# Lag of the window adds in the GpSimd edge pass, and lag of the second step in the VectorE node passes

A Trainium2 kernel in raw Bass, reviewed for correctness before it was run.

## The reference

~~~python
import numpy as np
import jax
import jax.numpy as jnp
def _softmax(x, axis=-1):
    return jax.nn.softmax(x, axis=axis)
def _gelu(x):
    return jax.nn.gelu(x, approximate=True)
def _silu(x):
    return jax.nn.silu(x)
def _sigmoid(x):
    return jax.nn.sigmoid(x)
def _layernorm(x, axis=-1, eps=1e-05):
    m = jnp.mean(x, axis=axis, keepdims=True)
    v = jnp.var(x, axis=axis, keepdims=True)
    return (x - m) / jnp.sqrt(v + eps)
def _scatter_add(tgt, idx, src, axis=0):
    return tgt.at[idx].add(src)
def _segment_sum(src, seg, n):
    return jax.ops.segment_sum(src, seg, n)
kernel_name = 'mk_gnn_preln_d1_gnn_r8_573406'
def setup_inputs(seed: int=0):
    np.random.seed(seed)
    _w = jnp.asarray
    def _rec_inputs():
        import jax
        import jax.numpy as jnp
        _gk = jax.random.key(seed)
        x = -0.000202 + 1 * jax.random.normal(jax.random.fold_in(_gk, 1), (6250, 128), jnp.float32)
        src = jax.random.randint(jax.random.fold_in(_gk, 2), (200000,), 0, 6250, jnp.int32)
        dst = jnp.minimum((6250 * jax.random.uniform(jax.random.fold_in(_gk, 3), (200000,)) ** 2.0).astype(jnp.int32), 49999)
        _o = jnp.argsort(dst, stable=True)
        src = src[_o]
        dst = dst[_o]
        edge_attr_128 = -5.16925e-05 + 1.00005 * jax.random.normal(jax.random.fold_in(_gk, 12), (200000, 128), jnp.float32)
        return (x, src, dst, edge_attr_128)
    x, src, dst, edge_attr_128 = _rec_inputs()
    def _L0_gnn_setup():
        import jax, jax.numpy as jnp
        import numpy as np
        C = 128
        N_NODES = 6250
        N_EDGES = 100000
        BN_EPS = 1e-05
        def batchnorm(h, w, b):
            mu = jnp.mean(h, axis=0)
            var = jnp.mean((h - mu) ** 2, axis=0)
            return (h - mu) * jax.lax.rsqrt(var + BN_EPS) * w + b
        key = jax.random.key(seed)
        ks = jax.random.split(key, 10)
        lim1 = 1.0 / np.sqrt(2 * C)
        lim2 = 1.0 / np.sqrt(2 * C)
        return {'x': jax.random.normal(ks[0], (N_NODES, C), dtype=jnp.float32), 'edge_index': jax.random.randint(ks[1], (2, N_EDGES), 0, N_NODES), 'edge_attr': jax.random.normal(ks[2], (N_EDGES, C), dtype=jnp.float32), 'u': jax.random.normal(ks[3], (256, C), dtype=jnp.float32), 'batch': jax.random.randint(ks[4], (N_NODES,), 0, 256), 'w1': jax.random.uniform(ks[5], (C, 2 * C), jnp.float32, -lim1, lim1), 'b1': jax.random.uniform(ks[6], (C,), jnp.float32, -lim1, lim1), 'bn1_w': jnp.ones((C,), jnp.float32), 'bn1_b': jnp.zeros((C,), jnp.float32), 'w2': jax.random.uniform(ks[7], (C, 2 * C), jnp.float32, -lim2, lim2), 'b2': jax.random.uniform(ks[8], (C,), jnp.float32, -lim2, lim2), 'bn2_w': jnp.ones((C,), jnp.float32), 'bn2_b': jnp.zeros((C,), jnp.float32)}
    _L0_gnn_all = _L0_gnn_setup()
    _L0_gnn_in = {k: v for k, v in _L0_gnn_all.items() if k in ('u', 'w1', 'b1', 'bn1_w', 'bn1_b', 'w2', 'b2', 'bn2_w', 'bn2_b')}
    del _L0_gnn_all
    return {'x': x, 'src': src, 'dst': dst, 'edge_attr_128': edge_attr_128, 'L0_gnn_u': _L0_gnn_in['u'], 'L0_gnn_w1': _L0_gnn_in['w1'], 'L0_gnn_b1': _L0_gnn_in['b1'], 'L0_gnn_bn1_w': _L0_gnn_in['bn1_w'], 'L0_gnn_bn1_b': _L0_gnn_in['bn1_b'], 'L0_gnn_w2': _L0_gnn_in['w2'], 'L0_gnn_b2': _L0_gnn_in['b2'], 'L0_gnn_bn2_w': _L0_gnn_in['bn2_w'], 'L0_gnn_bn2_b': _L0_gnn_in['bn2_b']}
def reference(x, src, dst, edge_attr_128, L0_gnn_u, L0_gnn_w1, L0_gnn_b1, L0_gnn_bn1_w, L0_gnn_bn1_b, L0_gnn_w2, L0_gnn_b2, L0_gnn_bn2_w, L0_gnn_bn2_b):
    import jax
    import jax.numpy as jnp
    def _L0_gnn_ref(x, edge_index, edge_attr, u, batch, w1, b1, bn1_w, bn1_b, w2, b2, bn2_w, bn2_b):
        import jax, jax.numpy as jnp
        import numpy as np
        C = 128
        N_NODES = 6250
        N_EDGES = 100000
        BN_EPS = 1e-05
        def batchnorm(h, w, b):
            mu = jnp.mean(h, axis=0)
            var = jnp.mean((h - mu) ** 2, axis=0)
            return (h - mu) * jax.lax.rsqrt(var + BN_EPS) * w + b
        row, col = (edge_index[0], edge_index[1])
        n = x.shape[0]
        h = jnp.concatenate([x[row], edge_attr], axis=1)
        h = h @ w1.T + b1
        h = jax.nn.elu(batchnorm(h, bn1_w, bn1_b))
        s = jax.ops.segment_sum(h, col, num_segments=n)
        cnt = jax.ops.segment_sum(jnp.ones((h.shape[0],), h.dtype), col, num_segments=n)
        agg = s / jnp.maximum(cnt, 1.0)[:, None]
        out = jnp.concatenate([x, agg], axis=1) @ w2.T + b2
        return jax.nn.elu(batchnorm(out, bn2_w, bn2_b))
    edge_index = jnp.stack([src, dst])
    batch0 = jnp.zeros((6250,), jnp.int32)
    h = jnp.maximum(_layernorm(x, axis=-1), 0.0)
    x = x + _L0_gnn_ref(h, edge_index, edge_attr_128, L0_gnn_u, batch0, L0_gnn_w1, L0_gnn_b1, L0_gnn_bn1_w, L0_gnn_bn1_b, L0_gnn_w2, L0_gnn_b2, L0_gnn_bn2_w, L0_gnn_bn2_b)
    return x
_drawn_inputs = setup_inputs
def setup_inputs(seed=0):
    import zlib
    import numpy as np
    out = dict(_drawn_inputs(seed))
    spreads = {'L0_gnn_bn1_w': (1.0, 0.586),
     'L0_gnn_bn1_b': (0.0, 0.8),
     'L0_gnn_bn2_w': (1.0, 0.2),
     'L0_gnn_bn2_b': (0.0, 0.1)}
    factors = {'L0_gnn_b1': 8.0, 'L0_gnn_b2': 8.0}
    for name, (base, spread) in spreads.items():
        noise = np.random.default_rng([zlib.crc32(name.encode()), seed]).standard_normal(out[name].shape)
        drawn = base * np.exp(spread * noise) if base else spread * noise
        out[name] = jnp.asarray(drawn.astype(out[name].dtype))
    for name, factor in factors.items():
        out[name] = (out[name] * factor).astype(out[name].dtype)
    return out
~~~

## The kernel before

This version passed the check below.

Parts that the change does not touch are left out, as marked.

~~~python
from contextlib import ExitStack
import concourse.bass as bass
from concourse import mybir
F32 = mybir.dt.float32
BF16 = mybir.dt.bfloat16
I32 = mybir.dt.int32
U32 = mybir.dt.uint32
ALU = mybir.AluOpType
ACT = mybir.ActivationFunctionType
AX_X = mybir.AxisListType.X
ds = bass.ds
P = 128
K = 4
GE = P * K
U = 12
H = 3
CU = U // H
EB = 6
NPS = 3
PU = U // 2
WIN = 48
HALF = 64
BANK = 512
LN_EPS = 1e-5
BN_EPS = 1e-5
LT = 7
def wait(eng, sem, value):
    if isinstance(value, int) and value <= 0:
        return
    eng.wait_ge(sem, value)
def norm(it, s, unroll):
    return it + s // unroll, s % unroll
def exists(it):
    return not (isinstance(it, int) and it < 0)
def gnn_kernel(nc, x, src, dst, edge_attr, w1, b1, bn1_w, bn1_b, w2, b2, bn2_w, bn2_b, out):
    N, C = x.shape
    E = edge_attr.shape[0]
    assert C == P
    NT = -(-N // P)
    NP = NT * P
    N_LAST = N - (NT - 1) * P
    LTURNS = NT // LT
    assert LTURNS * LT == NT
    FULL = E // GE
    TURNS = FULL // U
    SHORT = FULL - TURNS * U
    assert TURNS >= 3 and SHORT == EB and FULL % H == 0
    TAIL_ROWS = (E - FULL * GE) // K
    assert 0 < TAIL_ROWS < P and FULL * GE + TAIL_ROWS * K == E
    GROUPS = FULL + 1
    BLK = -(-GROUPS // P)
    B_ROWS = FULL - (BLK - 1) * P
    TAIL_E = TAIL_ROWS * K
    TAIL = (TURNS, SHORT)
    CHUNKS = FULL // H
    SWIN = BANK
    NWIN = -(-N // SWIN)
    TABLE = max(NWIN * SWIN, N + WIN)
    PARTS = TURNS - 1
    COLS = -(-N // PARTS)
    assert PARTS <= P and PARTS * COLS <= TABLE and 2 * GE + 2 * COLS <= GROUPS * K
    CH = BANK
    CHF = N // CH
# ... lines 64 to 66 left out
    CH_TAIL = N - CHF * CH
    assert CH_TAIL <= P
    p_dram = nc.dram_tensor("p_table", [NP, C], F32, kind="Internal").ap()
    z_dram = nc.dram_tensor("z_edges", [CHUNKS + 1, P, H * GE], F32, kind="Internal").ap()
    cnt_dram = nc.dram_tensor("counts", [PARTS * COLS], F32, kind="Internal").ap()
    inv_dram = nc.dram_tensor("inverse_counts", [PARTS * COLS], F32, kind="Internal").ap()
    base_dram = nc.dram_tensor("base_row_dram", [BLK * P], I32, kind="Internal").ap()
    with ExitStack() as ctx:
        def sb(name, shape, dt=F32):
            return ctx.enter_context(nc.sbuf_tensor(name, shape, dt))
        def sem(name):
            return ctx.enter_context(nc.semaphore(name))
        ps = ctx.enter_context(nc.psum_tensor("ps", [P, 8, BANK], F32))
# ... lines 80 to 99 left out
        IB = BLK * GE
# ... lines 101 to 270 left out
        def _(sp):
# ... lines 272 to 303 left out
            def turn_b(it, groups, base_step=False):
                for c in range(groups // H):
                    load_edges(it, c)
                    if base_step and c == 1:
# ... lines 308 to 310 left out
                        sp.dma_start(base_row[:, :], base_dram.rearrange("(o g) -> o g", o=1)).then_inc(base_in, 16)
                    before, slot = norm(it, c - 2, CU)
                    if exists(before):
                        store_z(before, slot)
            turn_b(0, U, base_step=True)
            with sp.Fori(1, TURNS) as it:
# ... lines 317 to 338 left out
            def invert_counts():
                sp.dma_start(cnt_dram.rearrange("(o n) -> o n", o=1), agg[0:1, 1, 0:PARTS * COLS]).then_inc(cnt_out, 16)
                sp.wait_ge(cnt_out, 16)
                sp.dma_start(cnt_part, cnt_dram.rearrange("(p n) -> p n", p=PARTS)).then_inc(cnt_in, 16)
                sp.wait_ge(cnt_step, 3)
                sp.dma_start(inv_dram.rearrange("(p n) -> p n", p=PARTS), inv_part).then_inc(inv_out, 16)
            def take_inverse(n):
                sp.dma_start(agg[:, 1, ds(n * COLS, COLS)], inv_dram[ds(n * COLS, COLS)].partition_broadcast(P)).then_inc(inv_in, 16)
            def turn_c(it, groups):
                for c in range(groups // H):
                    load_z(it, c)
                    if not isinstance(it, int) and c == 0:
                        sp.wait_ge(inv_out, 16)
                        take_inverse(it - 1)
                if isinstance(it, int) and it == 0:
                    sp.wait_ge(cnt_added, GROUPS + 1)
                    invert_counts()
            sp.wait_ge(flag_ready, 1)
            wide = sp.value_load(flag[0:1, 0:1], min_val=0, max_val=N)
            with sp.If(wide < WIN):
                edge_turns(sp, turn_c)
                sp.wait_ge(elu_ready, (TURNS - 1) * PU + -(-(SHORT + 1) // 2))
                sp.dma_start(zi_buf[:, SHORT, 0:TAIL_E], z_dram[CHUNKS, :, 0:TAIL_E]).then_inc(z_in[SHORT // H], 16)
            with sp.Else():
                all_z_stored()
                sp.wait_ge(z_counted, GROUPS)
                with sp.Fori(0, CHUNKS) as n:
                    for s in range(H):
                        sp.wait_ge(slow_elu, n * H + s + 1)
                        sp.dma_start(e_buf[:, 0, :], z_dram[ds(n, 1), :, s * GE:(s + 1) * GE].rearrange("n p f -> (n p) f")).then_inc(slow_in, 16)
                sp.wait_ge(slow_elu, FULL + 1)
                sp.dma_start(e_buf[:, 0, 0:TAIL_E], z_dram[CHUNKS, :, 0:TAIL_E]).then_inc(slow_in, 16)
                sp.wait_ge(slow_added, GROUPS * NWIN + 1)
                invert_counts()
                sp.wait_ge(inv_out, 16)
                with sp.Fori(0, PARTS) as n:
                    take_inverse(n)
            def store_res(it, s):
                wait(sp, res_ready, it * U3 + s + 1)
                sp.dma_start(out_full[:, ds(it * U3 + s, 1), :, :].rearrange("p n t c -> p (n t) c"),
                             res_buf[:, s, :].rearrange("p (t c) -> p t c", c=C)).then_inc(res_out[s], 16)
            with sp.Fori(0, TURNS3) as it:
                for s in range(U3):
                    store_res(it, s)
            sp.wait_ge(res_ready, CHF + 1)
            sp.dma_start(out[CHF * CH:N, :], res_buf[0:CH_TAIL, 0, 0:C]).then_inc(res_out[0], 16)
            sp.wait_ge(res_out[0], 16 * (TURNS3 + 1))
            for s in range(1, U3):
                sp.wait_ge(res_out[s], 16 * TURNS3)
        @block.gpsimd
        def _(pool):
            pool.memset(src_raw[:, BLK - 1, :], 0).then_inc(idx_cleared, 1)
            pool.memset(dst_raw[:, BLK - 1, :], 0).then_inc(idx_cleared, 1)
            pool.memset(x_sb[:, NT - 1, :], 0.0).then_inc(x_cleared, 1)
            pool.memset(ident[:, :], 0.0).then_inc(ident_zero, 1)
            pool.memset(ones_bf[:, :], 1.0).then_inc(consts_ready, 1)
            for const, value in ((minus_half, -0.5), (minus_one, -1.0), (ln_eps, LN_EPS)):
                pool.memset(const[:, :], value).then_inc(consts_ready, 1)
            pool.iota(iota[:, :], [[1, SWIN]], base=0, channel_multiplier=0,
                      allow_small_or_imprecise_dtypes=True).then_inc(consts_ready, 1)
            pool.wait_ge(ident_zero, 1)
            pool.affine_select(out=ident[:, :], in_=ident[:, :], compare_op=ALU.not_equal, fill=1.0,
                               base=0, pattern=[[-1, P]], channel_multiplier=1).then_inc(consts_ready, 1)
            pool.wait_ge(consts_ready, 6)
            for i in range(LTURNS):
                tiles = slice(i * LT, (i + 1) * LT)
                pool.wait_ge(ln_step, (i + 1) * LT)
                pool.tensor_tensor(rstd[:, tiles], ln_mv[:, tiles, 1], ln_eps[:, :], ALU.add).then_inc(ln_root, 1)
                pool.wait_ge(ln_root, 3 * i + 1)
                pool.tensor_tensor(rstd[:, tiles], rstd[:, tiles], minus_half[:, :], ALU.pow).then_inc(ln_root, 1)
                pool.wait_ge(ln_root, 3 * i + 2)
                pool.tensor_tensor(ln_bias[:, tiles], ln_mv[:, tiles, 0], rstd[:, tiles], ALU.mult).then_inc(ln_root, 1)
                pool.wait_ge(ln_root, 3 * i + 3)
                pool.tensor_tensor(ln_bias[:, tiles], ln_bias[:, tiles], minus_one[:, :], ALU.mult).then_inc(ln_ready, 1)
            def take_indices(it, c, n):
                for s in range(c * H, c * H + H):
                    wait(pool, g_in[s], 16 * K * it)
                pool.tensor_copy(idx_now[:, c * H:c * H + n, :], src_idx[:, ds(count(it, c * H), n), :]).then_inc(idx_copied, 1)
            def gather(s, rows):
                for k in range(K):
                    pool.indirect_dma_start(
                        out=g_buf[0:rows, s, k * C:(k + 1) * C], out_offset=None,
                        in_=p_dram[:, :],
                        in_offset=bass.IndirectOffsetOnAxis(ap=idx_now[0:rows, s, k:k + 1].bitcast(U32), axis=0),
                    ).then_inc(g_in[s], 16)
            def turn_b(it, groups):
                for c in range(groups // H):
                    pool.wait_ge(idx_copied, it * CU + c + 1)
                    wait(pool, z_ready, count(it - 1, c * H + H))
                    if isinstance(it, int) and it == 0 and c == 1:
                        pool.wait_ge(idx_kept, BLK)
                    if isinstance(it, int) and it == TURNS and c == groups // H - 1:
                        take_indices(TURNS, c + 1, 1)
                    else:
                        take_indices(*norm(it, c + 1, CU), H)
                    for s in range(c * H, c * H + H):
                        gather(s, P)
            pool.wait_ge(idx_kept, 1)
            take_indices(0, 0, H)
            pool.wait_ge(p_out, 16 * LTURNS)
            edge_turns(pool, turn_b)
            pool.wait_ge(idx_copied, CHUNKS + 1)
            pool.wait_ge(z_ready, count(TURNS - 1, SHORT + 1))
            gather(SHORT, TAIL_ROWS)
            pool.wait_ge(bn_step, 1)
            pool.tensor_scalar(bn_k[:, 0:1], bn_mv[:, 1:2], BN_EPS, None, ALU.add).then_inc(bn_root, 1)
            pool.wait_ge(bn_root, 1)
            pool.tensor_tensor(bn_k[:, 0:1], bn_k[:, 0:1], minus_half[:, 0:1], ALU.pow).then_inc(bn_root, 1)
            def line(it, q, groups, cols):
                m = it * PU + q
                for c in sorted({2 * q // H, (2 * q + groups - 1) // H}):
                    pool.wait_ge(z_in[c], 16 * (it + 1))
                wait(pool, elu_turned, m - NPS + 1)
            def line_now(it, q, groups, cols):
                f = q % NPS * 2
                pool.tensor_scalar(f_buf[:, f:f + 2, :].rearrange("p a b -> p (a b)")[:, 0:cols],
                                   zi_buf[:, 2 * q:2 * q + 2, :].rearrange("p a b -> p (a b)")[:, 0:cols],
                                   bn_k[:, 1:2], bn_k[:, 4:5], ALU.mult, ALU.add).then_inc(lin_ready, 1)
            def add_window(it, s):
                n = count(it, s)
                base = pool.value_load(base_row[0:1, ds(n, 1)], min_val=0, max_val=N - 1)
                wait(pool, win_copied, it * PU + s // 2 + 1)
                wait(pool, win_added, n)
                table = agg[:, 0, ds(base, WIN)]
                pool.tensor_tensor(table, table, win_sum[:, s // 2 % 2, s % 2, :], ALU.add).then_inc(win_added, 1)
            def turn_c(it, groups):
                for q in range(groups // 2):
                    after, slot = norm(it, q + 2, PU)
                    following = (after, slot, 2, 2 * GE)
                    if isinstance(it, int) and it == TURNS and slot == SHORT // 2:
                        following = (TURNS, slot, 1, TAIL_E)
                    ends = isinstance(it, int) and it == TURNS and slot > SHORT // 2
                    if not ends:
                        line(*following)
                    for s in range(2 * q - 6, 2 * q - 4):
                        before, slot = norm(it, s, U)
                        if exists(before):
                            add_window(before, slot)
                    if not ends:
                        line_now(*following)
            pool.wait_ge(flag_ready, 1)
            pool.wait_ge(base_in, 16)
            pool.wait_ge(bn1_ready, 1)
            wide = pool.value_load(flag[0:1, 0:1], min_val=0, max_val=N)
            with pool.If(wide < WIN):
                pool.wait_ge(z_ready, GROUPS)
                for q in range(2):
                    line(0, q, 2, 2 * GE)
                    line_now(0, q, 2, 2 * GE)
                edge_turns(pool, turn_c)
                for s in range(SHORT + 1):
                    add_window(*norm(TURNS, s, U))
                pool.wait_ge(win_added, GROUPS)
            with pool.Else():
                pool.wait_ge(slow_added, GROUPS * NWIN + 1)
            pool.wait_ge(inv_in, 16 * PARTS)
            def ratio(it, s, cols):
                n = it * U3 + s
                cs = ds(n * CH, cols)
                wait(pool, mean_ready, n - U3 + 1)
                pool.tensor_tensor(ratio_buf[:, s, 0:cols], agg[:, 0, cs], agg[:, 1, cs], ALU.mult).then_inc(ratio_ready, 1)
            node_chunks(pool, ratio)
            pool.wait_ge(bn_step, 6)
            pool.tensor_scalar(bn2_k[:, 0:1], bn2_mv[:, 1:2], BN_EPS, None, ALU.add).then_inc(bn_root, 1)
            pool.wait_ge(bn_root, 3)
            pool.tensor_tensor(bn2_k[:, 0:1], bn2_k[:, 0:1], minus_half[:, 0:1], ALU.pow).then_inc(bn_root, 1)
        @block.tensor
        def _(pe):
            pe.wait_ge(consts_ready, 6)
            pe.wait_ge(w_in, 32)
            for i, w in enumerate((w1_sb, w2_sb)):
                for j in range(2):
                    last = pe.transpose(ps[:, 6, (2 * i + j) * C:(2 * i + j + 1) * C], w[:, j * C:(j + 1) * C], ident[:, :])
            last.then_inc(w_turned, 1)
            def turn_indices(what, ready, value, first):
                pe.wait_ge(ready, value)
                for n in range(first, first + BLK):
                    if n >= 2:
                        pe.wait_ge(idx_kept, n - 1)
                    for k in range(K):
                        last = pe.transpose(ps[:, 7 - n % 2, k * P:(k + 1) * P], what[:, n - first, k:GE:K], ident[:, :])
                    last.then_inc(idx_turned, 1)
            tr_bank = ps[:, 0:2, :].rearrange("p a b -> p (a b)")
            p_bank = ps[:, 2:4, :].rearrange("p a b -> p (a b)")
            pe.wait_ge(wT_ready, 2)
            def turn_a(it):
                wait(pe, hT_copied, it)
                for t in range(LT):
                    pe.wait_ge(h_ready, it * LT + t + 1)
                    last = pe.transpose(tr_bank[:, t * P:(t + 1) * P], h_st[:, t * P:(t + 1) * P], ident[:, :])
                last.then_inc(h_turned, 1)
                pe.wait_ge(hT_copied, it + 1)
                wait(pe, p_added, it)
                for t in range(LT):
                    last = pe.matmul(p_bank[:, t * P:(t + 1) * P], hT_st[:, t * P:(t + 1) * P], wT[:, 0, :], start=True, stop=True)
                last.then_inc(p_product, 1)
            node_turns(pe, turn_a)
            turn_indices(src_f, idx_float, 1, 0)
            turn_indices(rel_f, rel_ready, BLK, BLK)
            turn_indices(dst_f, rel_ready, BLK, 2 * BLK)
            pe.wait_ge(span_step, 2)
            pe.wait_ge(idx_kept, 3 * BLK)
            pe.transpose(ps[0:1, 6, 0:P], dspan1[:, 0:1], ident[:, :]).then_inc(span_turned, 1)
            pe.wait_ge(p_added, LTURNS)
            pe.wait_ge(flag_ready, 1)
            def turn_edges(it, s, rows):
                n = count(it, s)
                if s % H == 0:
                    pe.wait_ge(e_in[s // H % 2], 16 * (uses(it, s, EB) + 1))
                wait(pe, eT_ready, n - NPS + 1)
                for k in range(K):
                    last = pe.transpose(edge_bank[s % NPS][:, k * rows:(k + 1) * rows],
                                        e_buf[0:rows, s % EB, k * C:(k + 1) * C], ident[0:rows, 0:rows])
                last.then_inc(e_turned, 1)
            def product(it, s, rows):
                n = count(it, s)
                bank = z_bank[s % NPS]
                pe.wait_ge(eT_ready, n + 1)
                wait(pe, z_saved, n - NPS + 1)
                pe.matmul(bank[:, 0:K * rows], wT[:, 1, :], t_buf[:, s % NPS, 0:K * rows], start=True, stop=False)
                pe.wait_ge(g_in[s], 16 * K * (it + 1))
                for k in range(K):
                    last = pe.matmul(bank[:, k * rows:(k + 1) * rows], g_buf[0:rows, s, k * C:(k + 1) * C],
                                     ident[0:rows, 0:rows], start=False, stop=(k == K - 1))
                last.then_inc(z_ready, 1)
            def window_counts(it, s, rows):
                n = count(it, s)
                pe.wait_ge(cnt_hot, n + 1)
                wait(pe, cnt_added, n)
                for k in range(K):
                    last = pe.matmul(win_bank[s % 2][:, 0:WIN], ones_bf[0:rows, :], hot_bf[0:rows, s % NPS, k, :],
                                     start=(k == 0), stop=(k == K - 1))
                last.then_inc(cnt_ready, 1)
            def turn_b(it, groups):
                for s in range(groups):
                    if isinstance(it, int) and it == TURNS and s == groups - 1:
                        turn_edges(*TAIL, TAIL_ROWS)
                    else:
                        turn_edges(*norm(it, s + 1, U), P)
                    window_counts(it, s, P)
                    product(it, s, P)
            turn_edges(0, 0, P)
            edge_turns(pe, turn_b)
            window_counts(*TAIL, TAIL_ROWS)
            product(*TAIL, TAIL_ROWS)
            pe.wait_ge(z_saved, GROUPS)
            pe.wait_ge(cnt_added, GROUPS + 1)
            pair_bank = [ps[:, 2 * b:2 * b + 2, :] for b in range(2)]
            def turn_elu(it, q, groups, rows):
                m = it * PU + q
                f = q % NPS * 2
                pe.wait_ge(elu_ready, m + 1)
                wait(pe, elu_edges, m - 2 + 1)
                for g in range(groups):
                    for k in range(K):
                        last = pe.transpose(pair_bank[q % 2][0:rows, g, k * C:(k + 1) * C],
                                            f_buf[:, f + g, k * rows:(k + 1) * rows], ident[:, :])
                last.then_inc(elu_turned, 1)
            def windows(it, q, groups, rows):
                m = it * PU + q
                pe.wait_ge(elu_edges, m + 1)
                pe.wait_ge(hot_ready, m + 1)
                wait(pe, rows_copied, m - 2 + 1)
                for k in range(K):
                    for g in range(groups):
                        last = pe.matmul(ps[g * HALF:(g + 1) * HALF, 4 + q % 2, 0:C], one_hot[0:rows, q % NPS, g, k, :],
                                         m_buf[0:rows, q % NPS * 2 + g, k * C:(k + 1) * C],
                                         start=(k == 0), stop=(k == K - 1), tile_position=(0, g * HALF))
                last.then_inc(win_ready, 1)
            def turn_windows(it, q, groups):
                m = it * PU + q
                used = groups * HALF
                pe.wait_ge(rows_copied, m + 1)
                wait(pe, win_copied, m - 2 + 1)
                pe.transpose(ps[:, 6 + q % 2, 0:used], win_rows[0:used, q % 2, :], ident[0:used, 0:used]).then_inc(win_turned, 1)
            def turn_c(it, groups):
                for q in range(groups // 2):
                    turn_elu(it, q, 2, P)
                    before, slot = norm(it, q - 2, PU)
                    if exists(before):
                        turn_windows(before, slot, 2)
                    before, slot = norm(it, q - 1, PU)
                    if exists(before):
                        windows(before, slot, 2, P)
            pe.wait_ge(flag_ready, 1)
            wide = pe.value_load(flag[0:1, 0:1], min_val=0, max_val=N)
# ... lines 625 to 673 left out
        def _(act):
# ... lines 675 to 715 left out
            def turn_b(it, groups):
                for s in range(groups):
                    keep_eT(it, s, P)
                    before, slot = norm(it, s - 1, U)
                    if exists(before):
                        keep_z(before, slot, P)
            edge_turns(act, turn_b)
            keep_eT(*TAIL, TAIL_ROWS)
# ... lines 724 to 740 left out
            def turn_c(it, groups):
                for q in range(groups // 2):
                    if isinstance(it, int) and it == TURNS and q == SHORT // 2 - 1:
                        exponent(TURNS, SHORT // 2, 1, TAIL_E)
                    else:
                        exponent(*norm(it, q + 1, PU), 2, 2 * GE)
                    before, slot = norm(it, q - 1, PU)
                    if exists(before):
                        keep_elu(before, slot, 2, P)
            act.wait_ge(flag_ready, 1)
            wide = act.value_load(flag[0:1, 0:1], min_val=0, max_val=N)
# ... lines 752 to 784 left out
        def _(dve):
# ... lines 786 to 804 left out
            AHEAD = 3
# ... lines 806 to 860 left out
            def turn_b(it, groups):
                for s in range(groups):
                    count_hot(it, s, P)
                    before, slot = norm(it, s - 1, U)
                    if exists(before):
                        add_counts(before, slot)
                        statistics(before, slot, P)
            edge_turns(dve, turn_b)
            count_hot(*TAIL, TAIL_ROWS)
# ... lines 870 to 878 left out
                dve.wait_ge(bn_step, first + 2)
                dve.tensor_tensor(k[:, 3:4], bias, k[:, 2:3], ALU.subtract).then_inc(bn_step, 1)
                dve.wait_ge(bn_step, first + 3)
                dve.tensor_scalar(k[:, 4:5], k[:, 3:4], 1.0, None, ALU.add).then_inc(bn_step, 1)
                dve.wait_ge(bn_step, first + 4)
            dve.wait_ge(z_counted, GROUPS)
            dve.bn_aggr(bn_mv[:, :], stats[:, :, :].rearrange("p n f -> p (n f)")).then_inc(bn_step, 1)
            bn_constants(bn_mv, bn_k, vecs[:, 0:1], vecs[:, 1:2], 1, 2)
            dve.engine_nop().then_inc(bn1_ready, 1)
            def elu(it, q, cols):
                m = it * PU + q
                f = q % NPS * 2
                line = f_buf[:, f:f + 2, :].rearrange("p a b -> p (a b)")[:, 0:cols]
                dve.wait_ge(lin_ready, m + 1)
                dve.wait_ge(exp_ready, m + 1)
                dve.scalar_tensor_tensor(out=line, in0=x_buf[q % NPS][:, 0:cols],
                                         scalar=1.0, in1=line, op0=ALU.min, op1=ALU.max).then_inc(elu_ready, 1)
            def sum_hot(it, q, groups, rows):
                m = it * PU + q
                wait(dve, win_ready, m - NPS + 1)
                hot(one_hot[0:rows, q % NPS, 0:groups, :, 0:WIN].rearrange("p g k w -> p (g k) w"),
                    count(it, 2 * q), groups, rows).then_inc(hot_ready, 1)
            def copy_rows(it, q, groups):
                m = it * PU + q
                used = groups * HALF
                dve.wait_ge(win_ready, m + 1)
                wait(dve, win_turned, m - 2 + 1)
                dve.tensor_copy(win_rows[0:used, q % 2, :], ps[0:used, 4 + q % 2, 0:C]).then_inc(rows_copied, 1)
            def copy_windows(it, q, groups):
                m = it * PU + q
                dve.wait_ge(win_turned, m + 1)
                wait(dve, win_added, 2 * (m - 1))
                dve.tensor_copy(win_sum[:, q % 2, 0:groups, :],
                                ps[:, 6 + q % 2, 0:groups * HALF].rearrange("p (g w) -> p g w", w=HALF)[:, :, 0:WIN]).then_inc(win_copied, 1)
            def invert_counts():
                dve.wait_ge(cnt_in, 16)
                dve.tensor_scalar(inv_part, cnt_part, 1.0, None, ALU.max).then_inc(cnt_step, 1)
                dve.wait_ge(cnt_step, 1)
                dve.reciprocal(inv_part, inv_part).then_inc(cnt_step, 1)
                dve.wait_ge(cnt_step, 2)
                dve.scalar_tensor_tensor(out=inv_part, in0=cnt_part, scalar=1.0, in1=inv_part, op0=ALU.min, op1=ALU.mult).then_inc(cnt_step, 1)
            def turn_c(it, groups):
                for q in range(groups // 2):
                    elu(it, q, 2 * GE)
                    if isinstance(it, int) and it == 0 and q == 2:
                        invert_counts()
                    sum_hot(it, q, 2, P)
                    before, slot = norm(it, q - 2, PU)
                    if exists(before):
                        copy_rows(before, slot, 2)
                    before, slot = norm(it, q - 3, PU)
                    if exists(before):
                        copy_windows(before, slot, 2)
            wide = dve.value_load(flag[0:1, 0:1], min_val=0, max_val=N)
            with dve.If(wide < WIN):
                edge_turns(dve, turn_c)
                elu(TURNS, SHORT // 2, TAIL_E)
                sum_hot(TURNS, SHORT // 2, 1, TAIL_ROWS)
                copy_rows(TURNS, SHORT // 2 - 2, 2)
                copy_windows(TURNS, SHORT // 2 - 3, 2)
                copy_rows(TURNS, SHORT // 2 - 1, 2)
                copy_windows(TURNS, SHORT // 2 - 2, 2)
                copy_rows(TURNS, SHORT // 2, 1)
                copy_windows(TURNS, SHORT // 2 - 1, 2)
                copy_windows(TURNS, SHORT // 2, 1)
            with dve.Else():
                for ahead in (slow_elu, slow_turned, slow_win):
                    dve.engine_nop().then_inc(ahead, 1)
                dve.wait_ge(cnt_added, GROUPS + 1)
                dve.memset(agg[:, 1, :], 0.0).then_inc(slow_added, 1)
                dve.wait_ge(slow_added, 1)
                def slow_group(n, rows):
                    line = z_buf[:, 0, 0:K * rows]
                    now = one_hot[:, 0, 0, 0, 0:K]
                    dve.wait_ge(slow_in, 16 * (n + 1))
                    dve.wait_ge(slow_turned, n + 1)
                    dve.tensor_scalar(line, e_buf[:, 0, 0:K * rows], bn_k[:, 1:2], bn_k[:, 4:5], ALU.mult, ALU.add).then_inc(slow_lin, 1)
                    dve.wait_ge(slow_lin, n + 1)
                    dve.wait_ge(slow_exp, n + 1)
                    dve.scalar_tensor_tensor(out=line, in0=t_buf[:, 0, 0:K * rows], scalar=1.0, in1=line,
                                             op0=ALU.min, op1=ALU.max).then_inc(slow_elu, 1)
                    dve.tensor_copy(now, abs_dst[:, ds(n, 1), :].rearrange("p n k -> p (n k)")).then_inc(slow_dst, 1)
                    with dve.Fori(0, NWIN) as w:
                        step = n * NWIN + w
                        dve.wait_ge(slow_dst, n * (NWIN + 1) + w + 1)
                        dve.wait_ge(slow_win, step + 1)
                        for k in range(K):
                            last = dve.tensor_scalar(z_buf[:, 2 + k, :], iota[:, :], now[:, k:k + 1], None, ALU.is_equal)
                        last.then_inc(slow_hot, 1)
                        dve.wait_ge(slow_hot, step + 1)
                        dve.tensor_scalar(now, now, float(SWIN), None, ALU.subtract).then_inc(slow_dst, 1)
                        dve.wait_ge(slow_win, step + 2)
                        table = agg[:, :, ds(w * SWIN, SWIN)]
                        dve.tensor_tensor(table, table, ps[:, 6:8, :], ALU.add).then_inc(slow_added, 1)
                        dve.wait_ge(slow_added, step + 2)
                with dve.Fori(0, FULL) as n:
                    slow_group(n, P)
                slow_group(FULL, TAIL_ROWS)
                invert_counts()
            def mean(it, s, cols):
                n = it * U3 + s
                dve.wait_ge(ratio_ready, n + 1)
                wait(dve, y_ready, n - U3 + 1)
                dve.scalar_tensor_tensor(out=t_buf[:, s, 0:cols], in0=agg[:, 1, ds(n * CH, cols)], scalar=0.0,
                                         in1=ratio_buf[:, s, 0:cols], op0=ALU.is_gt, op1=ALU.subtract).then_inc(mean_ready, 1)
            def node_statistics(it, s, cols):
                n = it * U3 + s
                dve.wait_ge(y_kept, n + 1)
                dve.bn_stats(stats2[:, ds(n, 1), :].rearrange("p n f -> p (n f)"), hT[:, ds(n * CH, cols)]).then_inc(y_counted, 1)
            def node_elu(it, s, cols):
                n = it * U3 + s
                line = node_buf[:, s, 0:cols]
                dve.wait_ge(ylin_ready, n + 1)
                dve.wait_ge(yexp_ready, n + 1)
                dve.scalar_tensor_tensor(out=line, in0=t_buf[:, s, 0:cols], scalar=1.0, in1=line,
                                         op0=ALU.min, op1=ALU.max).then_inc(yelu_ready, 1)
            def residual(it, s, cols):
                n = it * U3 + s
                tiles = -(-cols // P)
                rows = min(P, cols)
                dve.wait_ge(yelu_turned, n + 1)
                wait(dve, res_out[s], 16 * it)
                dve.scalar_tensor_tensor(out=res_buf[0:rows, s, 0:tiles * C], in0=turn_bank[s][0:rows, 0:tiles * C], scalar=-1.0,
                                         in1=x_sb[0:rows, ds(n * (CH // P), tiles), :].rearrange("p t c -> p (t c)"),
                                         op0=ALU.add, op1=ALU.add).then_inc(res_ready, 1)
            LAG = 2
            for first, second in ((mean, node_statistics), (node_elu, residual)):
                def turn_nodes(it, chunks, cols):
                    for s in range(chunks):
                        first(it, s, cols)
                        before, slot = norm(it, s - LAG, U3)
                        if exists(before):
                            second(before, slot, CH)
                turn_nodes(0, U3, CH)
                with dve.Fori(1, TURNS3) as it:
                    turn_nodes(it, U3, CH)
                turn_nodes(TURNS3, 1, CH_TAIL)
                second(TURNS3 - 1, U3 - 1, CH)
                second(TURNS3, 0, CH_TAIL)
                if first is mean:
                    dve.wait_ge(y_counted, CHF + 1)
                    dve.bn_aggr(bn2_mv[:, :], stats2[:, :, :].rearrange("p n f -> p (n f)")).then_inc(bn_step, 1)
                    bn_constants(bn2_mv, bn2_k, vecs[:, 3:4], vecs[:, 4:5], 6, 4)
                    dve.engine_nop().then_inc(bn2_ready, 1)
_INS = ["x", "src", "dst", "edge_attr_128", "L0_gnn_w1", "L0_gnn_b1", "L0_gnn_bn1_w", "L0_gnn_bn1_b",
        "L0_gnn_w2", "L0_gnn_b2", "L0_gnn_bn2_w", "L0_gnn_bn2_b"]
def kernel(**inputs):
    import numpy as _np
    import concourse.bacc as _bacc
    from concourse import mybir as _mybir
    from concourse.bass_utils import run_bass_kernel_spmd as _run
    nc = _bacc.Bacc("TRN2", target_bir_lowering=False, num_devices=1)
    arrays, args = {}, []
    for name in _INS:
        a = _np.ascontiguousarray(inputs[name])
        arrays[f"in_{name}"] = a
        args.append(nc.dram_tensor(f"in_{name}", a.shape, _mybir.dt.from_np(a.dtype), kind="ExternalInput").ap())
    shape = inputs["x"].shape
    args.append(nc.dram_tensor("out_0", shape, _mybir.dt.float32, kind="ExternalOutput").ap())
    gnn_kernel(nc, *args)
    r = _run(nc, [arrays], core_ids=[0])
    return r.results[0]["out_0"]
~~~

## The change

The window adds on GpSimd now trail the ELU pipeline by four pairs instead of three, so their inputs should be ready before the engine reaches them. The two adds of a pair are split around the affine op `line_now`, so the ELU input of a later pair is not held behind both adds. The drain after the edge turns starts at `SHORT - 2 * LAG` to cover the longer lag. The VectorE node passes get the same lag of four between `first` and `second`.

~~~diff
--- before.py
+++ after.py
@@ -460,8 +460,9 @@
                 wait(pool, win_copied, it * PU + s // 2 + 1)
                 wait(pool, win_added, n)
                 table = agg[:, 0, ds(base, WIN)]
                 pool.tensor_tensor(table, table, win_sum[:, s // 2 % 2, s % 2, :], ALU.add).then_inc(win_added, 1)
+            LAG = 4
             def turn_c(it, groups):
                 for q in range(groups // 2):
                     after, slot = norm(it, q + 2, PU)
                     following = (after, slot, 2, 2 * GE)
@@ -469,14 +470,15 @@
                         following = (TURNS, slot, 1, TAIL_E)
                     ends = isinstance(it, int) and it == TURNS and slot > SHORT // 2
                     if not ends:
                         line(*following)
-                    for s in range(2 * q - 6, 2 * q - 4):
-                        before, slot = norm(it, s, U)
-                        if exists(before):
-                            add_window(before, slot)
+                    before, slot = norm(it, 2 * q - 2 * LAG, U)
+                    if exists(before):
+                        add_window(before, slot)
                     if not ends:
                         line_now(*following)
+                    if exists(before):
+                        add_window(before, slot + 1)
             pool.wait_ge(flag_ready, 1)
             pool.wait_ge(base_in, 16)
             pool.wait_ge(bn1_ready, 1)
             wide = pool.value_load(flag[0:1, 0:1], min_val=0, max_val=N)
@@ -485,9 +487,9 @@
                 for q in range(2):
                     line(0, q, 2, 2 * GE)
                     line_now(0, q, 2, 2 * GE)
                 edge_turns(pool, turn_c)
-                for s in range(SHORT + 1):
+                for s in range(SHORT - 2 * LAG, SHORT + 1):
                     add_window(*norm(TURNS, s, U))
                 pool.wait_ge(win_added, GROUPS)
             with pool.Else():
                 pool.wait_ge(slow_added, GROUPS * NWIN + 1)
@@ -1000,9 +1002,9 @@
                 wait(dve, res_out[s], 16 * it)
                 dve.scalar_tensor_tensor(out=res_buf[0:rows, s, 0:tiles * C], in0=turn_bank[s][0:rows, 0:tiles * C], scalar=-1.0,
                                          in1=x_sb[0:rows, ds(n * (CH // P), tiles), :].rearrange("p t c -> p (t c)"),
                                          op0=ALU.add, op1=ALU.add).then_inc(res_ready, 1)
-            LAG = 2
+            LAG = 4
             for first, second in ((mean, node_statistics), (node_elu, residual)):
                 def turn_nodes(it, chunks, cols):
                     for s in range(chunks):
                         first(it, s, cols)
~~~

## The check

The check is the build for the chip, then a run in the instruction-level simulator with its race detector on. The run must end, and the outputs must be finite and agree with the reference within bounds. The ways it can end:

A. it passes
B. a data race: two accesses to the same memory (SBUF, PSUM or DRAM) that nothing orders, a PSUM bank conflict among them
C. a semaphore race: a wait that different increments can meet, or an increment or clear that is not ordered with a wait and can change what the wait sees
D. deadlock or hang: instructions wait on each other for ever, whether the build finds the cycle, the simulator stops, or the run times out
E. NaN or inf turns up in an output or on the way
F. wrong values: finite, but they differ from the reference by more than the check allows
G. a read of memory that was never written or still holds another tile's data, or an access out of bounds
H. the build refuses the kernel: no space, an operand or instruction that the hardware rules do not allow, or a check of the builder such as low-precision accumulation
I. the chip stops the program with an error

## The review, before the run

Sizes: `FULL` = 390, `TURNS` = 32, `SHORT` = 6, `PU` = 6, `GROUPS` = 391. In the node passes `CH` = 512, so `CHF` = 12 with a tail chunk of 106 nodes. That gives 13 chunks, 0 to 12.

**GpSimd edge pass**
- Coverage: the short turn runs q = 0..2 and adds s = -8..-3. The drain `range(SHORT - 2 * LAG, SHORT + 1)` adds s = -2..6. Nothing is skipped or repeated, and `win_added` reaches 391.
- Indices: `2 * q - 8` is even and at least -8, so `norm` goes back one turn at most. `slot + 1` is at most 11. The dynamic loop is safe because it starts at 1.
- `win_sum` has two slots. The VectorE copy of pair m waits `win_added, 2 * (m - 1)`, so pair m-2 has been read before it is overwritten. The larger lag does not weaken this.
- Cycle check:
  - GpSimd trip q needs `copy_windows(q-4)`, which VectorE issues on trip q-1. That copy needs pairs up to q-6 added, and GpSimd has already added up to q-5.
  - `line(q+2)` needs `elu_turned` for pair q-1. That needs VectorE past `copy_windows(q-5)`, which needs pairs only up to q-7. There is no cycle.
- `f_buf`: `line` still waits on `elu_turned` and `z_in` before `line_now`, so its reuse is ordered.
- `agg` table: each add waits `win_added, n`, so successive read-modify-writes stay ordered.

**VectorE node passes: the least trusted place**
`turn_nodes` runs `first(n)` and then `second(n - LAG)`. The epilogue is unchanged: `turn_nodes(TURNS3, 1, CH_TAIL)`, `second(TURNS3 - 1, U3 - 1, CH)`, `second(TURNS3, 0, CH_TAIL)`.
- With a lag of 2, the tail turn did second(10) and the two explicit calls did 11 and 12. That is all 13 chunks.
- With a lag of 4, the tail turn does second(8) and the explicit calls still do 11 and 12. Chunks 9 and 10 never get `node_statistics`.

`y_counted` is incremented once per `node_statistics`. `U3` is in a part not shown.
- `U3` = 4: turn 0 makes no call, the loop makes 8 (chunks 0..7), the tail turn 1 and the epilogue 2. The total is 11.
- `U3` = 6: 2 + 6 + 1 + 2 = 11.
- `U3` = 3: the loop makes 9 calls, the first of them on a bogus chunk. The total is 12.

In each case `dve.wait_ge(y_counted, CHF + 1)` needs 13 and no later VectorE instruction can supply the rest. VectorE stops before `bn_aggr`. GpSimd then stops at `pool.wait_ge(bn_step, 6)`, and SP stops waiting for `res_ready`. The second pass would likewise omit `residual` for chunks 9 and 10.

**Second danger, depending on `U3`**
`t_buf` is indexed by `s % NPS` earlier and by `s < U3` here, and `U3` may be 3. Then `norm(it, -4, 3)` gives `it - 2`, slot 2. At `it` = 1 that is chunk -1.

`exists` cannot reject it, because it tests only Python ints. `ds(n * CH, cols)` would start at -512 in `hT`, and `ds(n, 1)` at -1 in `stats2`. A bounds check at build or in the simulator could report this before the stall.

**Numerics and races**
No arithmetic changed. On valid chunks `node_statistics` still waits `y_kept` and `residual` still waits `yelu_turned`. A longer lag alone adds no unordered access there.

Chances: A 2%, B 4%, C 1%, D 50%, E 2%, F 2%, G 24%, H 14%, I 1%.

Forecast: D

## The result

The version deadlocked.

~~~text
DeadlockException: Deadlock detected!
simulate(): machine quiescent with 53 timeline(s) still parked — deadlock:
  core 0 I-1747: parked on SemWait { wait: SyncWait { sync_type: semaphore, id: 156, ant_name: Some("bn_step"), wait_mode: sem_ge_imm, wait_value: Some(6), wait_reg: None }, receive_overhead_ns: 35 }
  core 0 I-1749: parked on DeviceAcquire { device: Engine { engine: Pool, component: WAIT_STAGE }, role: OTHER, parts: DeviceParts { mask: 65535, mode: 0 } }
  core 0 I-3116: parked on DeviceAcquire { device: Engine { engine: PE, component: WAIT_STAGE }, role: OTHER, parts: DeviceParts { mask: 65535, mode: 0 } }
  core 0 I-3116: parked on SemWait { wait: SyncWait { sync_type: semaphore, id: 202, ant_name: Some("yelu_ready"), wait_mode: sem_ge_imm, wait_value: Some(1), wait_reg: None }, receive_overhead_ns: 29 }
  core 0 I-3117: parked on DeviceAcquire { device: Engine { engine: PE, component: WAIT_STAGE }, role: OTHER, parts: DeviceParts { mask: 65535, mode: 0 } }
  core 0 I-3118: parked on DeviceAcquire { device: Engine { engine: PE, component: WAIT_STAGE }, role: OTHER, parts: DeviceParts { mask: 65535, mode: 0 } }
  core 0 I-3119: parked on DeviceAcquire { device: Engine { engine: PE, component: WAIT_STAGE }, role: OTHER, parts: DeviceParts { mask: 65535, mode: 0 } }
  core 0 I-3121: parked on DeviceAcquire { device: Engine { engine: PE, component: WAIT_STAGE }, role: OTHER, parts: DeviceParts { mask: 65535, mode: 0 } }
  core 0 I-3122: parked on DeviceAcquire { device: Engine { engine: PE, component: WAIT_STAGE }, role: OTHER, parts: DeviceParts { mask: 65535, mode: 0 } }
  core 0 I-3123: parked on DeviceAcquire { device: Engine { engine: PE, component: WAIT_STAGE }, role: OTHER, parts: DeviceParts { mask: 65535, mode: 0 } }
  core 0 I-3124: parked on DeviceAcquire { device: Engine { engine: PE, component: WAIT_STAGE }, role: OTHER, parts: DeviceParts { mask: 65535, mode: 0 } }
  core 0 I-3133: parked on DeviceAcquire { device: Engine { engine: PE, component: WAIT_STAGE }, role: OTHER, parts: DeviceParts { mask: 65535
~~~

## The repair

A later version passed the same check. Against the failing version:

~~~diff
--- before.py
+++ after.py
@@ -997,19 +997,19 @@
             def residual(it, s, cols):
                 n = it * U3 + s
                 tiles = -(-cols // P)
                 rows = min(P, cols)
                 dve.wait_ge(yelu_turned, n + 1)
                 wait(dve, res_out[s], 16 * it)
                 dve.scalar_tensor_tensor(out=res_buf[0:rows, s, 0:tiles * C], in0=turn_bank[s][0:rows, 0:tiles * C], scalar=-1.0,
                                          in1=x_sb[0:rows, ds(n * (CH // P), tiles), :].rearrange("p t c -> p (t c)"),
                                          op0=ALU.add, op1=ALU.add).then_inc(res_ready, 1)
-            LAG = 4
+            LAG = 2
             for first, second in ((mean, node_statistics), (node_elu, residual)):
                 def turn_nodes(it, chunks, cols):
                     for s in range(chunks):
                         first(it, s, cols)
                         before, slot = norm(it, s - LAG, U3)
                         if exists(before):
                             second(before, slot, CH)
                 turn_nodes(0, U3, CH)
                 with dve.Fori(1, TURNS3) as it:
~~~

## Why

**The fault**

The fault is `LAG = 4` in the VectorE node passes. The drain after the loop was left as written for a lag of 2:

- `turn_nodes(TURNS3, 1, CH_TAIL)`
- `second(TURNS3 - 1, U3 - 1, CH)`
- `second(TURNS3, 0, CH_TAIL)`

There are 13 chunks, 0 to 12. The tail turn runs `first(12)` and then `second(12 - LAG)`, and the two explicit calls run `second` on 11 and 12. With a lag of 2 the tail turn covers chunk 10, so nothing is missing. With a lag of 4 it covers chunk 8, and chunks 9 and 10 get no `second`.

**The count**

`U3` and `TURNS3` are in a part left out. The uses show `TURNS3 * U3` to be 12. Each `node_statistics` increments `y_counted` once.

- Lag 2, `U3` of 2 or more: (`U3` - 2) + (12 - `U3`) + 1 + 2 = 13.
- Lag 4, `U3` of 4 or more: (`U3` - 4) + (12 - `U3`) + 1 + 2 = 11.
- Lag 4, `U3` = 3: 0 + 9 + 1 + 2 = 12. One of these calls is on chunk -1, because `exists` cannot reject a loop variable.

VectorE then reaches `dve.wait_ge(y_counted, CHF + 1)`, which needs 13. In the printed code only VectorE's own earlier `node_statistics` calls increment `y_counted`, so with 11 or 12 calls the wait can never be met.

**Who waits for whom**

- On VectorE, the code order is the first node pass, the `y_counted` wait, `bn_aggr` into `bn2_mv`, `bn_constants`, and then the second pass with `node_elu`.
- On GpSimd, `pool.wait_ge(bn_step, 6)` follows `node_chunks(pool, ratio)`. The first batch norm leaves `bn_step` at 5, and the sixth increment comes from the second `bn_aggr`. VectorE holds that behind its wait.
- The PE wait on `yelu_ready` for 1 needs the first `node_elu`, which is later still on VectorE.

These are the two semaphore waits in the printed message. The wait on `bn_step` places VectorE after the first batch norm and before the end of the second `bn_aggr`, and the wait on `yelu_ready` agrees with that. This is not a cycle: one engine waits for increments it has skipped, and the others stop behind it.

**The repair**

The repair is one line, `LAG = 2` in the node passes. It restores the coverage the drain assumes, so every chunk gets `node_statistics` and `residual`. That cures the fault rather than silencing the check. The same count would have left `residual` undone for chunks 9 and 10 in the second pass, which the failing run never reached.

The GpSimd changes have nothing to do with the deadlock. Their `LAG = 4`, the split adds and the drain from `SHORT - 2 * LAG` all remain in the version that passed. There the drain start was rewritten in terms of the lag.

**Not settled**

- The message is cut off and prints no wait on `y_counted`, so that stop is inferred from the code and the count.
- The value of `U3` is not shown. `U3` = 2 would give 13 calls at a lag of 4, two of them on chunks below 0, so a stall by count points to 3 or more.
- If `U3` is 3, one `bn_stats` call would also be at `ds(n * CH, cols)` with n = -1. No printed line reports that access.
- Keeping a lag of 4 with a drain over the last four chunks and a guard for early turns is not run.

## On a chip

It would harm a chip too: VectorE would wait for a semaphore value that no remaining instruction supplies, and the run would hang until it timed out. This rests on the code and on the Trainium skill's page Debugging Trainium Hangs, which lists unsatisfiable semaphore waits as a cause of kernel hangs.

## The review in hindsight

The review was right in both cause and letter. The deciding step was laying the unchanged drain beside the new lag: "the tail turn does second(8) and the explicit calls still do 11 and 12". It then counted `y_counted` against `CHF + 1` and named the GpSimd stop at `pool.wait_ge(bn_step, 6)`, which the tool printed.

It also cleared the GpSimd half by counting adds and waits, and the repair confirms this by leaving that half alone.

There is one small gap. It says "In each case" after trying `U3` = 3, 4 and 6, but not 2. At 2 the call count is 13, the wait would be met, and the bogus chunks would be the first fault instead. Its remark that `t_buf` is indexed by both `s % NPS` and `s` pointed to 3.

Its second danger, the access at chunk -1, is not confirmed by the printed message.

## What to carry to other kernels

When the lag of a software pipeline changes, recount the second stage item by item over prologue, loop and drain, and compare the total with the final wait. A drain written out as fixed calls encodes the old lag, while one computed from the lag moves with it, as the GpSimd drain here did. Also check how many turns back the lag reaches, because a guard that tests only Python integers does not protect a dynamic loop.
